# A change to a kernel

A Trainium2 kernel in Tile for eight cores. Each change is traced through the code before it is run; then its result is given, and at the end why.

## The inputs

From the reference program:

~~~python
kernel_name = 'mk_adaln_d2_jaxref_r8_508d01'
~~~

The reference program's inputs, by name, type and shape, before any split over the cores:

~~~text
L0_attn_x: bfloat16 [32, 256, 128]
L0_attn_Wq: bfloat16 [128, 128]
L0_attn_bq: bfloat16 [128]
L0_attn_Wk: bfloat16 [128, 128]
L0_attn_bk: bfloat16 [128]
L0_attn_Wv: bfloat16 [128, 128]
L0_attn_bv: bfloat16 [128]
L0_attn_Wo: bfloat16 [128, 128]
L0_attn_bo: bfloat16 [128]
L0_attn_slopes: bfloat16 [16]
L0_ffn_router_weight: bfloat16 [128, 16]
L0_ffn_gate_up_proj: bfloat16 [16, 128, 128]
L0_ffn_gate_up_proj_bias: bfloat16 [16, 128]
L0_ffn_down_proj: bfloat16 [16, 64, 128]
L0_ffn_down_proj_bias: bfloat16 [16, 128]
L0_c: bfloat16 [32, 128]
L0_wmod: bfloat16 [128, 768]
L1_attn_W_query: bfloat16 [16, 128, 8]
L1_attn_W_key: bfloat16 [16, 128, 8]
L1_attn_W_val: bfloat16 [16, 128, 8]
L1_attn_W_out: bfloat16 [16, 8, 128]
L1_ffn_router_w: bfloat16 [16, 128]
L1_ffn_Wg: bfloat16 [16, 128, 64]
L1_ffn_Wu: bfloat16 [16, 128, 64]
L1_ffn_Wd: bfloat16 [16, 64, 128]
L1_ffn_Sg: bfloat16 [128, 256]
L1_ffn_Su: bfloat16 [128, 256]
L1_ffn_Sd: bfloat16 [256, 128]
L1_ffn_shared_gate_w: bfloat16 [128, 1]
L1_c: bfloat16 [32, 128]
L1_wmod: bfloat16 [128, 768]
~~~

## The kernel

This version passes the check below.

~~~python
import functools
import math
from contextlib import ExitStack
import numpy as np
import concourse.bass as bass
from concourse import mybir
from concourse.kernels.custom_comms.operand import DstId, remote_transfer
from concourse.libnrt import (
    PhysicalAddress,
    get_dma_mask_from_physical,
    logical_to_physical_core_id,
)
AF = mybir.ActivationFunctionType
ALU = mybir.AluOpType
F32 = mybir.dt.float32
BF = mybir.dt.bfloat16
HF = mybir.dt.float16
RSQ8 = 1.0 / math.sqrt(8.0)
CORES = ("core_a", "core_b", "hbm")
PEF = 0.85
GLIM = 7.0 * 1.702 / (1.0 + math.exp(-7.0 * 1.702))
def input_shard_spec():
    return {
        "L0_attn_x": (CORES, None, None),
        "L0_c": (CORES, None),
        "L1_c": (CORES, None),
    }
@functools.cache
def _route(logical, node_parity):
    rank = logical % 8
    ps = logical_to_physical_core_id(logical, node_parity, trn_type="TRN2")
    pd = logical_to_physical_core_id(logical - rank, node_parity, trn_type="TRN2")
    return rank, PhysicalAddress.from_phys(pd), get_dma_mask_from_physical(ps, pd)
def kernel(tc, ins, outs):
    with ExitStack() as es:
        _body(tc, ins, outs[0], es)
def _body(tc, ins, out, es):
    nc = tc.nc
    V, S, G, T = nc.vector, nc.scalar, nc.gpsimd, nc.tensor
    cst = es.enter_context(tc.sbuf_pool(name="cst", bufs=1))
    wk = es.enter_context(tc.sbuf_pool(name="wk", bufs=2))
    psc = es.enter_context(tc.psum_pool(name="psc", bufs=2))
    pcp = es.enter_context(tc.psum_pool(name="pc", bufs=1))
    pfp = es.enter_context(tc.psum_pool(name="pf", bufs=3))
    drp = es.enter_context(tc.tile_pool(name="dr", bufs=2, space=bass.MemoryType.DRAM))
    def c_tile(shape, dt, name):
        return cst.tile(shape, dt, name=name)
    es.enter_context(tc.manual_schedule(engines={
        mybir.EngineType.PE, mybir.EngineType.DVE, mybir.EngineType.Pool, mybir.EngineType.Activation}))
    def load(dst, src, eng=None):
        (eng or nc.sync).dma_start(out=dst, in_=src)
    x0 = c_tile([128, 8, 128], BF, "x0")
    xr = ins["L0_attn_x"].rearrange("b (p t) d -> p b (t d)", t=2)
    arrive = {}
    def first(key, dst, src):
        load(dst, src)
        arrive[key] = 3.0 + .38 * len(arrive)
    cT = c_tile([128, 2, 4], BF, "cT")
    wm = [c_tile([128, 768], BF, f"wm{l}") for l in range(2)]
    wqkvo = c_tile([128, 4, 128], BF, "wqkvo")
    bq = c_tile([128, 1], BF, "bq")
    bcol = c_tile([128, 1], BF, "bcol")
    bo = c_tile([1, 128], BF, "bo")
    slp = c_tile([128, 16], BF, "slp")
    def first_x(b):
        first(f"x{b}", x0[:, 2 * b:2 * b + 2, :].rearrange("p t d -> p (t d)"), xr[:, b])
    first("c0", cT[:, 0], ins["L0_c"].rearrange("b d -> d b"))
    first_x(0)
    first("Wq", wqkvo[:, 0, :], ins["L0_attn_Wq"][:, :])
    first("wm0", wm[0][:], ins["L0_wmod"][:, :])
    first("Wk", wqkvo[:, 1, :], ins["L0_attn_Wk"][:, :])
    first("bq", bq[:], ins["L0_attn_bq"][:].unsqueeze(1))
    first("Wv", wqkvo[:, 2, :], ins["L0_attn_Wv"][:, :])
    first("slp", slp[:], ins["L0_attn_slopes"][:].partition_broadcast(128))
    first_x(1)
    first_x(2)
    first("Wo", wqkvo[:, 3, :], ins["L0_attn_Wo"][:, :])
    first("bv", bcol[:], ins["L0_attn_bv"][:].unsqueeze(1))
    first("bo", bo[:], ins["L0_attn_bo"][:].unsqueeze(0))
    first_x(3)
    first("c1", cT[:, 1], ins["L1_c"].rearrange("b d -> d b"))
    first("wm1", wm[1][:], ins["L1_wmod"][:, :])
    rwb = [c_tile([128, 16], BF, "rwb0"), c_tile([128, 1], BF, "rwb1")]
    rw = [c_tile([128, 16], F32, "rw0"), c_tile([128, 17], F32, "rw1")]
    load(rwb[0][:], ins["L0_ffn_router_weight"][:, :])
    gu0 = c_tile([128, 16, 128], BF, "gu0")
    load(gu0[:], ins["L0_ffn_gate_up_proj"].rearrange("e d f -> d e f"))
    gbr = c_tile([128, 16, 64], BF, "gbr")
    ubr = c_tile([128, 16, 64], BF, "ubr")
    gub = ins["L0_ffn_gate_up_proj_bias"].rearrange("e (f t) -> t (e f)", t=2)
    wd = [c_tile([128, 8, 128], BF, "wd0"), c_tile([128, 10, 128], BF, "wd1")]
    load(wd[0][:], ins["L0_ffn_down_proj"].rearrange("(c e) f d -> (e f) c d", e=2))
    db = c_tile([128, 128], BF, "db")
    w1 = c_tile([128, 3, 16, 8], BF, "w1")
    for i, n in enumerate(("query", "key", "val")):
        load(w1[:, i], ins["L1_attn_W_" + n].rearrange("h d k -> d h k"))
    w1o = c_tile([128, 128], BF, "w1o")
    load(w1o[:], ins["L1_attn_W_out"].rearrange("h v e -> (h v) e"))
    rw1r = c_tile([16, 128], BF, "rw1r")
    load(rw1r[:], ins["L1_ffn_router_w"][:, :])
    load(rwb[1][:], ins["L1_ffn_shared_gate_w"][:, :])
    wg1 = c_tile([128, 1280], BF, "wg1")
    wu1 = c_tile([128, 1280], BF, "wu1")
    for t, e, s in ((wg1, "Wg", "Sg"), (wu1, "Wu", "Su")):
        load(t[:, 0:1024].rearrange("p (e f) -> p e f", e=16), ins["L1_ffn_" + e].rearrange("e d f -> d e f"))
        load(t[:, 1024:1280], ins["L1_ffn_" + s][:, :])
    load(wd[1][:, 0:8], ins["L1_ffn_Wd"].rearrange("(c e) f d -> (e f) c d", e=2))
    load(wd[1][:, 8:10], ins["L1_ffn_Sd"].rearrange("(c p) d -> p c d", p=128))
    identf = c_tile([128, 128], F32, "identf")
    identh = c_tile([128, 128], HF, "identh")
    identb = c_tile([128, 128], BF, "identb")
    mhalf = c_tile([128, 1], F32, "mhalf")
    hmask = c_tile([128, 4], F32, "hmask")
    kpi = c_tile([128, 2], mybir.dt.int32, "kpi")
    ones2 = c_tile([128, 256], BF, "ones2")
    kp = c_tile([128, 2], F32, "kp")
    vx = [[c_tile([128, 2, 16, 10], BF if l == 0 else HF, f"vx{l}{b}") for b in range(4)] for l in range(2)]
    ev = [c_tile([128, 7, 256 * n], BF, f"ev{k}") for k, n in enumerate((2, 1, 1))]
    x1 = [c_tile([128, 8, 128], F32, f"x1_{l}") for l in range(2)]
    x2 = [c_tile([128, 8, 128], F32, "x2"), c_tile([128, 8, 128], BF, "y")]
    xin = [x0, x2[0]]
    now = [0.0]
    free = {"V": 0.0, "G": 0.0, "T": 0.0, "S": 0.0}
    psum_free = [0.0, 0.0, 0.0]
    ready_list = []
    LAT = 0.1
    class Task:
        def __init__(self, fn, eng, cost, deps=(), prio=0, al=False, fr=False, gcost=0.0, lat=0.0):
            self.fn, self.eng, self.cost, self.deps, self.prio = fn, eng, cost * (PEF if eng == "T" else 1.0), [x for x in deps if x is not None], prio
            self.al, self.fr, self.gcost, self.lat, self.end = al, fr, gcost, lat, None
            ready_list.append(self)
        def ok(self):
            t = now[0]
            for x in self.deps:
                if x.end is None or x.end + (x.lat if x.eng == self.eng else max(x.lat, LAT)) > t + 1e-9:
                    return False
            return not self.al or min(psum_free) <= t
        def emit(self, eng=None):
            eng = eng or self.eng
            cost = self.gcost if (self.eng in "XN" and eng == "G") else self.cost
            if self.al:
                psum_free[psum_free.index(min(psum_free))] = 1e9
            self.fn(eng) if self.eng in "XN" else self.fn()
            self.end = max(now[0], free[eng]) + cost
            free[eng] = self.end
            if self.fr:
                psum_free[psum_free.index(1e9)] = self.end + LAT
            if self in ready_list:
                ready_list.remove(self)
    def pick(eng):
        if free[eng] > now[0] + 1e-9:
            return
        own = [x for x in ready_list if (x.eng == eng or (eng == "V" and x.eng == "N")) and x.ok()]
        if own:
            return min(own, key=lambda x: x.prio).emit(eng)
        if eng in "VG":
            both = [x for x in ready_list if x.eng == "X" and x.ok()]
            if eng == "G":
                ahead = [x.prio for x in ready_list if x.eng in "VN" and x.ok()]
                both += [x for x in ready_list if x.eng == "N" and x.ok() and sum(p < x.prio for p in ahead) >= 3]
            if both:
                min(both, key=lambda x: x.prio).emit(eng)
    def engine(e):
        return V if e == "V" else G
    def ln_tasks(src, t0, l, k, dst, dep, prio):
        box = {}
        def stats():
            sv = wk.tile([128, 2, 6], F32, name="st", bufs=4)
            mv = box["mv"] = wk.tile([128, 2, 2], F32, name="mv", bufs=4)
            for t in range(2):
                V.bn_stats(sv[:, t, :], src[:, t0 + t, :])
            for t in range(2):
                V.bn_aggr(mv[:, t, :], sv[:, t, :])
        def rstd():
            rs = box["rs"] = wk.tile([128, 2], F32, name="rs", bufs=4)
            G.tensor_scalar(rs[:], box["mv"][:, :, 1], 1e-5, None, ALU.add)
            G.tensor_tensor(rs[:], rs[:], mhalf[:, 0:1].to_broadcast([128, 2]), ALU.pow)
        def norm(e):
            xn = box["xn"] = wk.tile([128, 2, 128], F32 if k else HF, name=f"xn{k}", bufs=3)
            for t in range(2):
                engine(e).tensor_scalar(xn[:, t, :], src[:, t0 + t, :], box["mv"][:, t, 0:1], box["rs"][:, t:t + 1],
                                        ALU.subtract, ALU.mult)
        def tr():
            box["pm"] = pfp.tile([128, 2, 128], F32 if k else HF, name="m_ln", tag="f")
            for t in range(2):
                T.transpose(box["pm"][:, t, :], box["xn"][:, t, :], (identf if k else identh)[:])
        def ev_():
            bb = t0 // 2
            V.tensor_scalar(dst[:], box["pm"][:].rearrange("p t d -> p (t d)"),
                            modc[l][:, k + 1, bb:bb + 1], modc[l][:, k, bb:bb + 1], ALU.mult, ALU.add)
        x = Task(stats, "V", .7, [dep], prio)
        x = Task(rstd, "G", .95, [x, marks["idn"]], prio - .5)
        x = Task(norm, "N", .5, [x], prio, gcost=1.55)
        x = Task(tr, "T", .34 if k else .22, [x, marks["idn"]], prio, al=True)
        return Task(ev_, "V", .34, [x, marks["modc"][l]], prio, fr=True)
    qk = {}
    def pre_tasks(l, b, dep, prio):
        hT = wk.tile([128, 256], HF, name="hT1", bufs=3)
        qm = wk.tile([128, 4, 256], HF, name="qm", bufs=4)
        kT = wk.tile([128, 256], HF, name="kT", bufs=4)
        box = {}
        x = ln_tasks(xin[l], 2 * b, l, 0, hT, dep, prio)
        def qkm():
            pm = box["qk"] = pfp.tile([128, 2, 256], F32, name="m_qk", tag="f")
            T.matmul(pm[:, 0, :], lhsT=wqT[l], rhs=hT[:], start=True, stop=True)
            T.matmul(pm[:, 1, :], lhsT=wkT[l], rhs=hT[:], start=True, stop=True)
        def qke():
            q = box["q"] = wk.tile([128, 256], HF, name="q", bufs=3)
            if l == 0:
                V.tensor_scalar(q[:], box["qk"][:, 0, :], bqf[:], None, ALU.add)
            else:
                V.tensor_copy(q[:], box["qk"][:, 0, :])
        def kke():
            V.tensor_copy(kT[:], box["qk"][:, 1, :])
        def kv():
            pm = box["kv"] = pfp.tile([128, 256], F32, name="m_v", tag="f")
            for kt in range(2):
                T.matmul(pm[:, 128 * kt:128 + 128 * kt], lhsT=hT[:, 128 * kt:128 * kt + 128], rhs=wvT[l], start=True, stop=True)
        def kve():
            pm = box["kv"]
            dst = vx[l][b][:].rearrange("p k h c -> p (k h) c")[:, :, 0:8]
            src = pm[:].rearrange("p (kh d) -> p kh d", d=8)
            if l == 0 and not exact[0]:
                V.tensor_tensor(dst, src, eb[:].rearrange("p k h -> p (k h)").unsqueeze(2).to_broadcast([128, 32, 8]), ALU.mult)
            else:
                V.tensor_copy(dst, src)
        def fin(half):
            for i in (2 * half, 2 * half + 1):
                V.tensor_scalar(qm[:, i, :], box["q"][:], hmask[:, i:i + 1], None, ALU.mult)
        h = x
        x = Task(qkm, "T", .45, [x] + marks["wqk"][l], prio, al=True)
        y = Task(qke, "V", .4, [x], prio)
        y = Task(kke, "V", .34, [y], prio, fr=True)
        y = Task(lambda: fin(0), "V", .4, [y], prio)
        f1 = Task(lambda: fin(1), "V", .4, [y], prio)
        z = Task(kv, "T", .25, [h] + marks["wv"][l], prio, al=True)
        z = Task(kve, "V", .34, [z], prio, fr=True)
        qk[l, b] = (qm, kT, y, f1, z)
    ctxs = {}
    class Unit:
        def __init__(self, mm, act, mm_cost, act_cost, table, after=None):
            self.mm, self.act, self.mc, self.ac, self.table, self.after = mm, act, mm_cost * PEF, act_cost, table, after
    exact = [False]
    zs = [c_tile([128, 4, 32, 2], F32, f"zs{l}") for l in range(2)]
    zc = c_tile([128, 4, 32, 2], F32, "zc")
    zok = c_tile([128, 2], F32, "zok")
    zbf = c_tile([128, 2], BF, "zbf")
    zall = c_tile([128, 8, 2], BF, "zall")
    zmin = c_tile([128, 1], BF, "zmin")
    zint = c_tile([1, 1], mybir.dt.int32, "zint")
    kcol = c_tile([128, 2, 128], F32, "kcol")
    kci = c_tile([128, 2, 128], mybir.dt.int32, "kci")
    sl8 = c_tile([128, 16], F32, "sl8")
    def range_tasks(l):
        lo, hi = ((2.0 ** -40, 2.0 ** 60), (2.0 ** -60, 2.0 ** 100))[l]
        def rng():
            V.tensor_scalar(zc[:], zs[l][:], lo, hi, ALU.max, ALU.min)
            V.tensor_tensor(zc[:], zc[:], zs[l][:], ALU.is_equal)
            V.tensor_reduce(zok[:, l:l + 1], zc[:].rearrange("p b h c -> p (b h c)"), mybir.AxisListType.X, ALU.min)
            if l == 1:
                V.tensor_copy(zbf[:], zok[:])
        Task(rng, "V", .8, [last_cn[0]], 34.5)
    def units_e(l, b):
        qm, kT, _, _, _ = qk[l, b]
        out = []
        for u in range(8):
            i, jp = u // 2, u % 2
            box = {}
            def mm(i=i, jp=jp, box=box):
                s = box["s"] = psc.tile([128, 2, 2, 256], F32, name="s", tag="sc")
                for kt in range(2):
                    for jj in range(2):
                        j = 2 * jp + jj
                        T.matmul(s[:, jj, kt, :], lhsT=kT[32 * j:32 * j + 32, 128 * kt:128 * kt + 128],
                                 rhs=qm[32 * j:32 * j + 32, i, :], start=True, stop=True, tile_position=(32 * j, 0))
            def act(box=box):
                p = box["p"] = wk.tile([128, 2, 2, 256], BF, name="p", bufs=5)
                S.activation(p[:], box["s"][:], AF.Exp, scale=RSQ8)
            def act_exact(i=i, jp=jp, box=box):
                s = psc.tile([128, 2, 2, 256], F32, name="s", tag="sc")
                for jj in range(2):
                    j = 2 * jp + jj
                    for qt in range(2):
                        T.matmul(s[:, jj, qt, :], lhsT=qm[32 * j:32 * j + 32, i, 128 * qt:128 * qt + 128],
                                 rhs=kT[32 * j:32 * j + 32, :], start=True, stop=True, tile_position=(32 * j, 0))
                st, mx = xst, xmx
                for jj in range(2):
                    h = 4 * (2 * jp + jj) + i
                    for qt in range(2):
                        if l == 0:
                            V.scalar_tensor_tensor(st[:, jj, qt, :], kcol[:].rearrange("p t k -> p (t k)"), sl8[:, h:h + 1], s[:, jj, qt, :], ALU.mult, ALU.add)
                        else:
                            V.tensor_copy(st[:, jj, qt, :], s[:, jj, qt, :])
                V.tensor_reduce(mx[:], st[:].rearrange("p j q k -> p (j q) k"), mybir.AxisListType.X, ALU.max)
                V.tensor_tensor(st[:].rearrange("p j q k -> p (j q) k"), st[:].rearrange("p j q k -> p (j q) k"),
                                mx[:].unsqueeze(2).to_broadcast([128, 4, 256]), ALU.subtract)
                pq = xpq
                S.activation(pq[:], st[:], AF.Exp, scale=RSQ8)
                pt = psc.tile([128, 2, 2, 256], HF, name="s", tag="sc")
                for jj in range(2):
                    for kt in range(2):
                        for qt in range(2):
                            T.transpose(pt[:, jj, kt, 128 * qt:128 * qt + 128], pq[:, jj, qt, 128 * kt:128 * kt + 128], identh[:])
                p = box["p"] = wk.tile([128, 2, 2, 256], BF, name="p", bufs=5)
                V.tensor_copy(p[:], pt[:])
            def pv(i=i, jp=jp, box=box, u=u):
                if u == 0:
                    ctxs[l, b] = pcp.tile([128, 2, 16, 10], F32, name="ctx")
                ctx, p = ctxs[l, b], box["p"]
                for jj in range(2):
                    h = 4 * (2 * jp + jj) + i
                    for qt in range(2):
                        for kt in range(2):
                            T.matmul(ctx[:, qt, h, :], lhsT=p[:, jj, kt, 128 * qt:128 * qt + 128], rhs=vx[l][b][:, kt, h, :],
                                     start=(kt == 0), stop=(kt == 1))
            def after(exp, pv=pv, u=u):
                deps = [exp, qk[l, b][4], last_cn[0] if u == 0 else None]
                x = Task(pv, "T", .2, deps, -900)
                if u == 7:
                    chain(l, b, x)
            if exact[0]:
                mm, act = (lambda: None), act_exact
            out.append(Unit(mm, act, .43, .91, 0, after))
        return out
    last_cn = [None]
    cns = []
    def chain(l, b, pv):
        prio = PRIO[l, b]
        box = {}
        def norm():
            ctx = ctxs[l, b]
            rz = wk.tile([128, 2, 16], F32, name="rz")
            if not exact[0]:
                V.tensor_copy(zs[l][:, b], ctx[:, :, :, 8:10].rearrange("p q h c -> p (q h) c"))
            V.reciprocal(rz[:], ctx[:, :, :, 8])
            cn = box["cn"] = wk.tile([128, 2, 128], HF, name="cn")
            V.tensor_tensor(cn[:].rearrange("p q (h d) -> p (q h) d", h=16), ctx[:].rearrange("p q h c -> p (q h) c")[:, :, 0:8],
                            rz[:].rearrange("p q h -> p (q h)").unsqueeze(2).to_broadcast([128, 32, 8]), ALU.mult)
        def tr():
            box["pm"] = pfp.tile([128, 2, 128], HF, name="m_ct", tag="f")
            for qt in range(2):
                T.transpose(box["pm"][:, qt, :], box["cn"][:, qt, :], identh[:])
        def ce():
            box["cT"] = wk.tile([128, 2, 128], HF, name="cT_")
            V.tensor_copy(box["cT"][:], box["pm"][:])
        def wo():
            pm = box["pm"] = pfp.tile([128, 2, 128], F32, name="m_o", tag="f")
            for qt in range(2):
                T.matmul(pm[:, qt, :], lhsT=box["cT"][:, qt, :], rhs=wog[l][:, b, :], start=True, stop=(l == 1))
                if l == 0:
                    T.matmul(pm[:, qt, :], lhsT=ones2[:, 0:128], rhs=bob[:, b, :], start=False, stop=True)
        def res():
            V.tensor_tensor(x1[l][:, 2 * b:2 * b + 2, :], box["pm"][:], xin[l][:, 2 * b:2 * b + 2, :], ALU.add)
        x = last_cn[0] = Task(norm, "V", .75, [pv], -900)
        cns.append(x)
        if len(cns) in (4, 8) and not exact[0]:
            range_tasks(l)
        x = Task(tr, "T", .25, [x], prio, al=True)
        x = Task(ce, "V", .2, [x], prio, fr=True)
        x = Task(wo, "T", .26, [x, marks["wo", l]], prio, al=True)
        x = Task(res, "V", .34, [x], prio, fr=True)
        route_tasks(l, b, x, prio)
    ff = {}
    def route_tasks(l, b, dep, prio):
        nr = 16 if l == 0 else 17
        hF = wk.tile([128, 256], F32, name="hF", bufs=2)
        hT = wk.tile([128, 256], HF, name="hT2", bufs=4)
        f = ff[l, b] = dict(hT=hT)
        box = {}
        x = ln_tasks(x1[l], 2 * b, l, 2, hF, dep, prio)
        def cast(e):
            engine(e).tensor_copy(hT[:], hF[:])
        f["h"] = Task(cast, "N", .2, [x], prio, gcost=.3)
        def rmm():
            pm = box["pm"] = pfp.tile([128, 2, 17], F32, name="m_r", tag="f")
            for t in range(2):
                T.matmul(pm[:, t, 0:nr], lhsT=hF[:, 128 * t:128 * t + 128], rhs=rw[l][:], start=True, stop=True)
        def top2():
            pm = box["pm"]
            m8 = wk.tile([128, 2, 8], F32, name="m8")
            for t in range(2):
                V.max(m8[:, t, :], pm[:, t, 0:16])
            mask = box["mask"] = wk.tile([128, 2, 17], F32, name="mask", bufs=4)
            ms = wk.tile([128, 2, 1], F32, name="ms")
            V.tensor_tensor(ms[:], m8[:, :, 0:1], m8[:, :, 1:2], ALU.add)
            V.tensor_tensor(mask[:, :, 0:16], pm[:, :, 0:16], m8[:, :, 1:2].to_broadcast([128, 2, 16]), ALU.is_ge)
            d = box["d"] = wk.tile([128, 2, 17], F32, name="d")
            V.scalar_tensor_tensor(d[:, :, 0:16], ms[:].to_broadcast([128, 2, 16]), -0.5, pm[:, :, 0:16], ALU.mult, ALU.add)
            if l == 1:
                V.memset(mask[:, :, 16:17], 1.0)
                V.tensor_scalar(d[:, :, 16:17], pm[:, :, 16:17], 0.5, None, ALU.mult)
        def tanh():
            tt = box["tt"] = wk.tile([128, 2, 17], F32, name="tt")
            S.activation(tt[:, :, 0:nr], box["d"][:, :, 0:nr], AF.Tanh)
        def w2():
            w = box["w"] = wk.tile([128, 2, 17], HF, name="w2")
            V.scalar_tensor_tensor(w[:, :, 0:nr], box["tt"][:, :, 0:nr], 1.0, box["mask"][:, :, 0:nr], ALU.add, ALU.mult)
        def wtr():
            box["pm"] = pfp.tile([17, 2, 128], HF, name="m_wT", tag="f")
            for t in range(2):
                T.transpose(box["pm"][0:nr, t, :], box["w"][:, t, 0:nr], identh[:])
        def wout():
            wT = f["wT"] = wTs[b]
            V.tensor_scalar(wT[0:nr, :], box["pm"][0:nr].rearrange("p t q -> p (t q)"), 0.5, None, ALU.mult)
            wdr = drp.tile([17, 256], HF, name="wdr", bufs=4)
            wb = f["wb"] = wk.tile([128, 9, 256], HF, name="wb", bufs=4)
            load(wdr[0:nr, :], wT[0:nr, :])
            for e in range(2):
                load(wb[64 * e:64 * e + 64, 0:8, :], wdr[e:16:2, :].partition_broadcast(64))
            if l == 1:
                load(wb[:, 8, :], wdr[16, :].partition_broadcast(128))
        x = Task(rmm, "T", .2, [x, marks["rw", l]], prio, al=True)
        x = Task(top2, "V", .7, [x], prio, fr=True)
        x = f["tanh"] = Task(tanh, "S", .2, [x], prio)
        x = Task(w2, "V", .15, [x], prio)
        x = Task(wtr, "T", .2, [x], prio, al=True)
        f["w"] = Task(wout, "V", .2, [x], prio, fr=True, lat=6.2)
    def units_s(l, b):
        nch = 8 if l == 0 else 10
        f = ff[l, b]
        hT = f["hT"]
        f["sg"] = wk.tile([128, 10, 256], HF, name="sg", bufs=4)
        sg = f["sg"]
        f["sunits"] = {}
        out = []
        for c0 in range(0, nch, 4):
            n = min(4, nch - c0)
            box = {}
            def mm(c0=c0, n=n, box=box):
                s = box["s"] = psc.tile([128, 4, 256], F32, name="sgp", tag="sc")
                for k in range(n):
                    c = c0 + k
                    if l == 0:
                        wgt = gu0[:].rearrange("p e (f t) -> p e f t", t=2)[:, 2 * c:2 * c + 2, :, 0]
                        T.matmul(s[:, k, :], lhsT=wgt, rhs=hT[:], start=True, stop=False)
                        T.matmul(s[:, k, :], lhsT=gbr[:, 2 * c:2 * c + 2, :].rearrange("p e f -> p (e f)"), rhs=ones2[:, 0:256], start=False, stop=True)
                    else:
                        T.matmul(s[:, k, :], lhsT=wg1[:, 128 * c:128 * c + 128], rhs=hT[:], start=True, stop=True)
            def act(c0=c0, n=n, box=box):
                S.activation(sg[:, c0:c0 + n, :], box["s"][:, 0:n, :], AF.Silu, scale=(1.702 if l == 0 else 1.0))
            def after(x, c0=c0, n=n):
                for c in range(c0, c0 + n):
                    f["sunits"][c] = x
                if c0 + n == nch:
                    up_tasks(l, b)
            out.append(Unit(mm, act, n * .18 * (2 if l == 0 else 1), .06 + .213 * n, 18, after))
        return out
    def up_tasks(l, b):
        prio = PRIO[l, b]
        nst = 4 if l == 0 else 5
        f = ff[l, b]
        hT, sg = f["hT"], f["sg"]
        act = wk.tile([128, 10, 256], HF, name="act", bufs=3)
        us, gws, ucs, gls = {}, {}, {}, {}
        def glin(k):
            gls[k] = wk.tile([128, 2, 256], HF, name="gl", bufs=3)
            V.tensor_scalar(gls[k][:], sg[:, 2 * k:2 * k + 2, :], GLIM, 1.0 / 1.702, ALU.min, ALU.mult)
        def gate_w(k, e):
            wb = f["wb"]
            cs = slice(2 * k, 2 * k + 2)
            gws[k] = wk.tile([128, 2, 256], HF, name="gw", bufs=6)
            wbs = wb[:, cs, :] if k < 4 else wb[:, 8:9, :].to_broadcast([128, 2, 256])
            engine(e).tensor_tensor(gws[k][:], gls[k][:] if l == 0 else sg[:, cs, :], wbs, ALU.mult)
        def u_mm(k):
            u = us[k] = pfp.tile([128, 2, 256], F32, name="u", tag="f")
            for i in range(2):
                c = 2 * k + i
                if l == 0:
                    wup = gu0[:].rearrange("p e (f t) -> p e f t", t=2)[:, 2 * c:2 * c + 2, :, 1]
                    T.matmul(u[:, i, :], lhsT=wup, rhs=hT[:], start=True, stop=False)
                    T.matmul(u[:, i, :], lhsT=ubr[:, 2 * c:2 * c + 2, :].rearrange("p e f -> p (e f)"), rhs=ones2[:, 0:256], start=False, stop=True)
                else:
                    T.matmul(u[:, i, :], lhsT=wu1[:, 128 * c:128 * c + 128], rhs=hT[:], start=True, stop=True)
        def clip(k):
            ucs[k] = wk.tile([128, 2, 256], HF, name="uc", bufs=4)
            V.tensor_scalar(ucs[k][:], us[k][:], -6.0, 8.0, ALU.max, ALU.min)
        def prod(k):
            V.tensor_tensor(act[:, 2 * k:2 * k + 2, :], us[k][:] if l else ucs[k][:], gws[k][:], ALU.mult)
        ps, cl = [], []
        for k in range(nst):
            su = f["sunits"][2 * k + 1]
            pk = prio + .01 * k
            g = Task(functools.partial(glin, k), "V", .21, [f["w"], su, ps[k - 3] if k >= 3 else None], pk) if l == 0 else None
            g = Task(functools.partial(gate_w, k), "X", .34, [g, f["w"], su], pk, gcost=1.11)
            u = Task(functools.partial(u_mm, k), "T", .78 if l == 0 else .4, [f["w"], f["h"]] + ([ps[k - 2]] if k >= 2 else []) + ([g] if l == 1 else []), pk + .02, al=True)
            if l == 0:
                u = Task(functools.partial(clip, k), "V", .6, [u], pk, fr=True)
                ps.append(Task(functools.partial(prod, k), "V", .34, [u, g], pk))
            else:
                ps.append(Task(functools.partial(prod, k), "V", .61, [u, g], pk, fr=True))
        box = {}
        nch = 2 * nst
        def down(t):
            if t == 0:
                box["pm"] = pfp.tile([128, 2, 128], F32, name="m_d", tag="f")
            pm = box["pm"]
            for c in range(nch):
                T.matmul(pm[:, t, :], lhsT=act[:, c, 128 * t:128 * t + 128], rhs=wd[l][:, c, :], start=(c == 0), stop=(l == 1 and c == nch - 1))
            if l == 0:
                T.matmul(pm[:, t, :], lhsT=f["wT"][:, 128 * t:128 * t + 128], rhs=db[:], start=False, stop=True)
        def dmul():
            tmp = box["tmp"] = wk.tile([128, 2, 128], F32, name="tmp")
            V.tensor_tensor(tmp[:], box["pm"][:], gbs[l][:, b:b + 1, :].to_broadcast([128, 2, 128]), ALU.mult)
        def dadd(e):
            engine(e).tensor_tensor(x2[l][:, 2 * b:2 * b + 2, :], box["tmp"][:], x1[l][:, 2 * b:2 * b + 2, :], ALU.add)
        x = Task(lambda: down(0), "T", .086 * (nch + 1), ps[-3:], prio, al=True)
        x = Task(lambda: down(1), "T", .086 * (nch + 1), [x], prio)
        x = Task(dmul, "V", .34, [x], prio, fr=True)
        x = Task(dadd, "N", .34, [x], prio, gcost=.65)
        if l == 0:
            pre_tasks(1, b, x, prio)
    PRIO = {(l, b): 10 * (4 * l + b) for l in range(2) for b in range(4)}
    PRIO[1, 3] = 35
    class Arrival:
        eng, lat = "Q", 0.0
        def __init__(self, key):
            self.end = arrive[key]
    arrive["rw"] = 20.0
    dma = {k: Arrival(k) for k in arrive}
    def ident():
        G.memset(mhalf[:], -0.5)
        G.memset(identf[:], 1.0)
        G.affine_select(out=identf[:], in_=identf[:], compare_op=ALU.is_equal, fill=0.0, base=0, pattern=[[-1, 128]], channel_multiplier=1)
        G.tensor_copy(identh[:], identf[:])
        G.tensor_copy(identb[:], identf[:])
    def iota():
        G.iota(kpi[:], pattern=[[1, 2]], base=0, channel_multiplier=2)
    def hm():
        V.reduce_sum(hmask[:], identf[:].rearrange("p (j i r) -> p i j r", j=4, i=4), axis=mybir.AxisListType.XY)
        V.memset(ones2[:], 1.0)
    idn = Task(ident, "G", 1.0, [], -990)
    iot = Task(iota, "G", .1, [], -980)
    hmt = Task(hm, "V", .5, [idn], -700)
    modc = [c_tile([128, 4, 4], F32, f"modc{l}") for l in range(2)]
    wog = [c_tile([128, 4, 128], HF, f"wog{l}") for l in range(2)]
    gbs = [c_tile([128, 4, 128], F32, f"gbs{l}") for l in range(2)]
    gaps = [c_tile([4, 256], HF, f"gr_{l}") for l in range(2)]
    sel = c_tile([4, 4, 128], BF, "sel")
    bob = c_tile([128, 4, 128], HF, "bob")
    br = c_tile([1, 128], F32, "br")
    wTs = [c_tile([128, 256], HF, f"wT{b}") for b in range(4)]
    sps = [c_tile([128, 2, 4], BF, f"sp{l}") for l in range(2)]
    wt0 = c_tile([128, 4, 128], BF, "wt0")
    bqf = c_tile([128, 1], F32, "bqf")
    slm = c_tile([128, 16], F32, "slm")
    eb = c_tile([128, 2, 16], F32, "eb")
    wqT = [wt0[:, 0, :], w1[:, 0].rearrange("p h k -> p (h k)")]
    wkT = [wt0[:, 1, :], w1[:, 1].rearrange("p h k -> p (h k)")]
    wvT = [wt0[:, 2, :], w1[:, 2].rearrange("p h k -> p (h k)")]
    woT = [wt0[:, 3, :], w1o[:]]
    def silu_c(l, dep, prio):
        ch = c_tile([128, 4], F32, f"ch{l}")
        th = c_tile([128, 4], F32, f"th{l}")
        sc_ = c_tile([128, 4], F32, f"sc_{l}")
        def split():
            V.scalar_tensor_tensor(sc_[:], th[:], 1.0, ch[:], ALU.add, ALU.mult)
            V.tensor_copy(sps[l][:, 0, :], sc_[:])
            V.tensor_tensor(sps[l][:, 1, :], sc_[:], sps[l][:, 0, :], ALU.subtract)
        x = Task(lambda: V.tensor_scalar(ch[:], cT[:, l], 0.5, None, ALU.mult), "V", .1, [dep], prio)
        x = Task(lambda: S.activation(th[:], ch[:], AF.Tanh), "S", .15, [x], prio)
        return Task(split, "V", .35, [x], prio)
    def mod_cols(l, deps, prio):
        box = {}
        def mm():
            pm = box["pm"] = pfp.tile([128, 4, 4], F32, name="m_mod", tag="f")
            for k, i in enumerate((0, 1, 3, 4)):
                for h in range(2):
                    T.matmul(pm[:, k, :], lhsT=wm[l][:, 128 * i:128 * i + 128], rhs=sps[l][:, h, :], start=(h == 0), stop=(h == 1))
        def evac():
            V.tensor_copy(modc[l][:, 0::2, :], box["pm"][:, 0::2, :])
            V.tensor_scalar(modc[l][:, 1::2, :], box["pm"][:, 1::2, :], 1.0, None, ALU.add)
        x = Task(mm, "T", .3, deps, prio, al=True)
        return Task(evac, "V", .2, [x], prio, fr=True)
    def mod_rows(l, deps, prio):
        box = {}
        s2 = c_tile([4, 256], F32, f"s2_{l}")
        ag = c_tile([4, 256], F32, f"ag_{l}")
        def mm():
            pm = box["pm"] = pfp.tile([4, 2, 128], F32, name="m_g", tag="f")
            for k, i in enumerate((2, 5)):
                for h in range(2):
                    T.matmul(pm[:, k, :], lhsT=sps[l][:, h, :], rhs=wm[l][:, 128 * i:128 * i + 128], start=(h == 0), stop=(h == 1))
        def clamp():
            pmf = box["pm"][:].rearrange("p a b -> p (a b)")
            V.tensor_scalar(s2[:], pmf, 0.0, 0.5, ALU.is_ge, ALU.subtract)
            V.scalar_tensor_tensor(ag[:], s2[:], 4.0, pmf, ALU.mult, ALU.mult)
        def clamp2():
            V.scalar_tensor_tensor(gaps[l][:], ag[:], 0.5, s2[:], ALU.max, ALU.mult)
        x = Task(mm, "T", .5, deps, prio, al=True)
        x = Task(clamp, "V", .75, [x], prio, fr=True)
        return Task(clamp2, "V", .34, [x], prio)
    def fold(l, half, deps, prio):
        bs = slice(2 * half, 2 * half + 2)
        box = {}
        def mm():
            ps = box["ps"] = pfp.tile([128, 2, 256], F32, name="gbc", tag="f")
            for b in range(2):
                T.matmul(ps[:, b, :], lhsT=sel[:, 2 * half + b, :], rhs=gaps[l][:], start=True, stop=True)
        def wo_():
            V.tensor_tensor(wog[l][:, bs], box["ps"][:, :, 0:128], woT[l].unsqueeze(1).to_broadcast([128, 2, 128]), ALU.mult)
        def bo_():
            V.tensor_tensor(bob[0:1, bs], box["ps"][0:1, :, 0:128], br[:].unsqueeze(1).to_broadcast([1, 2, 128]), ALU.mult)
        def gb_():
            V.tensor_copy(gbs[l][:, bs], box["ps"][:, :, 128:256])
        x = Task(mm, "T", .47, deps, prio, al=True)
        x = Task(wo_, "V", .34, [x], prio)
        if l == 0:
            x = Task(bo_, "V", .34, [x], prio)
        Task(gb_, "V", .34, [x], prio, fr=True)
        return x
    def tr_w(lo, hi, deps, prio):
        box = {}
        def mm():
            pm = box["pm"] = pfp.tile([128, hi - lo, 128], BF, name="m_wt", tag="f")
            for i in range(lo, hi):
                T.transpose(pm[:, i - lo, :], wqkvo[:, i, :], identb[:])
        x = Task(mm, "T", .11 * (hi - lo), [idn] + deps, prio, al=True)
        return Task(lambda: V.tensor_copy(wt0[:, lo:hi], box["pm"][:]), "V", .07 + .07 * (hi - lo), [x], prio, fr=True)
    def alibi():
        V.tensor_scalar(slm[:], slp[:], 255.0, 0.0, ALU.mult, ALU.max)
        V.tensor_copy(kp[:], kpi[:])
        V.tensor_copy(bqf[:], bq[:])
        for kt in range(2):
            V.scalar_tensor_tensor(eb[:, kt, :], slp[:], kp[:, kt:kt + 1], slm[:], ALU.mult, ALU.subtract)
    def bo_row():
        box = {}
        def mm():
            pm = box["pm"] = pfp.tile([1, 128], F32, name="m_bo", tag="f")
            T.matmul(pm[:], lhsT=bcol[:], rhs=woT[0], start=True, stop=False)
            T.matmul(pm[:], lhsT=ones2[0:1, 0:1], rhs=bo[:], start=False, stop=True)
        x = Task(mm, "T", .35, [wot, dma["bv"], dma["bo"], hmt], 1.2, al=True)
        return Task(lambda: V.tensor_copy(br[:], box["pm"][:]), "V", .2, [x], 1.2, fr=True)
    def rw_t(prio):
        box = {}
        def mm():
            box["pm"] = pfp.tile([128, 16], BF, name="m_rw", tag="f")
            T.transpose(box["pm"][:], rw1r[:], identb[0:16, 0:16])
        def evac():
            V.tensor_copy(rw[1][:, 0:16], box["pm"][:])
            V.tensor_copy(rw[1][:, 16:17], rwb[1][:])
        x = Task(mm, "T", .15, [idn, dma["rw"]], prio, al=True)
        return Task(evac, "V", .15, [x], prio, fr=True)
    def vones(l, b):
        if l == 0:
            G.tensor_copy(vx[0][b][:, :, :, 8:9], eb[:].unsqueeze(3))
            G.memset(vx[0][b][:, :, :, 9:10], 1.0)
        else:
            G.memset(vx[1][b][:, :, :, 8:10], 1.0)
    def sel_copy():
        G.tensor_copy(sel[:], identf[0:4, 0:4].unsqueeze(2).to_broadcast([4, 4, 128]))
        G.memset(bob[:], 0.0)
    x = silu_c(0, dma["c0"], -950)
    mc0 = mod_cols(0, [x, dma["wm0"]], -950)
    wqkt = tr_w(0, 2, [dma["Wq"], dma["Wk"]], -900)
    wvt = tr_w(2, 3, [dma["Wv"]], -880)
    x = Task(alibi, "V", .5, [dma["slp"], dma["bq"], iot], -890)
    ebt = Task(lambda: S.activation(eb[:], eb[:], AF.Exp), "S", .15, [x], -890)
    marks = {"modc": {0: mc0, 1: None}, "wqk": {0: [wqkt, hmt, x], 1: []}, "wv": {0: [wvt, ebt], 1: []}, "idn": idn}
    for b in range(4):
        Task(functools.partial(vones, 0, b), "G", .3, [ebt], -850 if b == 0 else 1)
        pre_tasks(0, b, dma[f"x{b}"], -880 if b == 0 else b)
    selt = Task(sel_copy, "G", 1.0, [idn], .5)
    wot = tr_w(3, 4, [dma["Wo"]], 1.2)
    br_ = bo_row()
    x = mod_rows(0, [mc0], 1.2)
    x = fold(0, 0, [x, selt, br_], 1.2)
    marks["wo", 0] = fold(0, 1, [x], 1.2)
    marks["rw", 0] = Task(lambda: V.tensor_copy(rw[0][:], rwb[0][:]), "V", .1, [dma["rw"]], 4)
    def pads(b):
        if b == 0:
            G.memset(gbr[:].bitcast(F32), 0.0)
            load(gbr[0:1].rearrange("p e f -> p (e f)"), gub[0:1, :])
        elif b == 1:
            G.memset(ubr[:].bitcast(F32), 0.0)
            G.memset(ubr[0:2], 1.0)
            load(ubr[0:1].rearrange("p e f -> p (e f)"), gub[1:2, :])
        elif b == 2:
            G.memset(db[:], 0.0)
            load(db[0:16, :], ins["L0_ffn_down_proj_bias"][:, :])
    for b in range(3):
        Task(functools.partial(pads, b), "G", (.5, 1.4, .2)[b], [], 1.5)
    for b in range(4):
        Task(functools.partial(G.memset, wTs[b][:], 0.0), "G", .3, [], 2)
    def layer1(dep):
        x = silu_c(1, dep, 4)
        Task(functools.partial(vones, 1, 0), "G", .2, [dep], 5)
        x = marks["modc"][1] = mod_cols(1, [x], 4)
        x = mod_rows(1, [x], 4)
        x = fold(1, 0, [x], 4)
        marks["wo", 1] = fold(1, 1, [x], 4)
        marks["rw", 1] = rw_t(4)
    layer1(qk[0, 3][4])
    for b in range(1, 4):
        Task(functools.partial(vones, 1, b), "G", .2, [], 5)
    for e in ev:
        ef = e[:].bitcast(F32)
        for r in range(7):
            Task(functools.partial(G.memset, ef[:, r, :], 0.0), "G", .22, [], 99)
    outr = out.rearrange("(r b) (p t) d -> p r b (t d)", r=8, t=2)
    def send(cc, ev, k, b0, nb, s0=0):
        src = x2[1][:, 2 * b0:2 * b0 + 2 * nb, :].rearrange("p t d -> p (t d)")
        for arm in tc.SwitchCoreId([mybir.EngineType.Pool], n=256):
            rank, pa0, mask = _route(arm.logical, arm.node_id_4 & 1)
            if rank == 0:
                cc.wait_inc(cc.sems[s0 + k], 7 * 8, acquire=[ev[k][:]])
            else:
                eng = [e for e in range(16) if mask >> e & 1][:8]
                cc.remote_dma_fused([remote_transfer(
                    dst_ids=[DstId(rid=pa0.rid, pnc=pa0.pnc)], dma_engine_mask=sum(1 << e for e in eng),
                    remote_sem=cc.sems[s0 + k].sem, src=src, dst=ev[k][:, rank - 1, :])])
        for b in range(nb):
            load(outr[:, 0, b0 + b], x2[1][:, 2 * (b0 + b):2 * (b0 + b) + 2, :].rearrange("p t d -> p (t d)"), S if b else None)
            load(outr[:, 1:8, b0 + b], ev[k][:, :, 256 * b:256 * b + 256], S if b else None)
    def run():
        todo = [(l, b) for l in range(2) for b in range(4)]
        sdone = set()
        sc_free = [0.0, 0.0]
        cur, queue = None, []
        table = 0
        acts = []
        n_done = 0
        while todo or queue or acts or ready_list:
            t = now[0]
            if min(sc_free) <= t and free["T"] <= t and len(acts) < 2:
                if not queue or (queue[0].table == 0 and len(queue) % 4 == 0):
                    for key, f in ff.items():
                        if key not in sdone and f["h"].end is not None and f["h"].end + LAT <= t:
                            sdone.add(key)
                            queue[:0] = units_s(*key)
                            break
                if (not queue and todo and todo[0] in qk and all(x.end is not None and x.end + LAT <= t for x in qk[todo[0]][2:4])):
                    queue = units_e(*todo.pop(0))
                if queue:
                    un = queue.pop(0)
                    sc_free[sc_free.index(min(sc_free))] = 1e9
                    un.mm()
                    free["T"] = t + un.mc
                    acts.append((un, t + un.mc + LAT))
            if free["S"] <= t:
                small = [x for x in ready_list if x.eng == "S" and x.ok()]
                if small:
                    min(small, key=lambda x: x.prio).emit()
                elif acts and acts[0][1] <= t:
                    un, _ = acts.pop(0)
                    start = max(t, free["S"] + 1.28) if un.table != table else t
                    table = un.table
                    un.act()
                    x = Task(lambda: None, "S", 0.0)
                    ready_list.remove(x)
                    x.end = free["S"] = start + un.ac
                    sc_free[sc_free.index(1e9)] = x.end + LAT
                    un.after(x)
            for k in "TVG":
                pick(k)
            now[0] += .05
    run()
    xst = c_tile([128, 2, 2, 256], F32, "xst")
    xmx = c_tile([128, 4], F32, "xmx")
    xpq = c_tile([128, 2, 2, 256], HF, "xpq")
    ev2 = [c_tile([128, 7, 256 * n], BF, f"ew{k}") for k, n in enumerate((2, 1, 1))]
    cc = es.enter_context(tc.collective(replica_groups=[list(range(8))], shared_outs=[e[:] for e in ev + ev2] + [zall[:]], sems=7))
    cc.wait_entry_barrier(synchronizes=[e[:] for e in ev + ev2] + [zall[:]])
    cc.remote_dma_broadcast_einops(zall[:], zbf[:], remote_sem=cc.sems[6], repeat="R p f -> S p R f")
    send(cc, ev, 0, 0, 2)
    send(cc, ev, 1, 2, 1)
    send(cc, ev, 2, 3, 1)
    cc.wait_inc(cc.sems[6], 16, acquire=[zall[:]])
    V.tensor_reduce(zmin[:], zall[:].rearrange("p r l -> p (r l)"), mybir.AxisListType.X, ALU.min)
    zps = pfp.tile([1, 1], F32, name="m_z", tag="f")
    T.matmul(zps[:], lhsT=zmin[:], rhs=ones2[:, 0:1], start=True, stop=True)
    V.tensor_copy(zint[:], zps[:])
    n_ok = nc.values_load(zint[0:1, 0:1], min_val=0, max_val=128)
    with tc.If(n_ok < 128, preferred_fallthrough_block=False):
        exact[0] = True
        qk.clear()
        ff.clear()
        cns.clear()
        last_cn[0] = None
        for b in range(4):
            G.memset(wTs[b][:], 0.0)
            for l in range(2):
                G.memset(vx[l][b][:, :, :, 8:10], 1.0)
        G.iota(kci[:], pattern=[[1, 2], [2, 128]], base=0, channel_multiplier=0)
        V.tensor_copy(kcol[:], kci[:])
        V.tensor_scalar(sl8[:], slp[:], math.sqrt(8.0), None, ALU.mult)
        for b in range(4):
            pre_tasks(0, b, None, b)
        run()
        for k, (b0, nb) in enumerate(((0, 2), (2, 1), (3, 1))):
            send(cc, ev2, k, b0, nb, 3)
~~~

## The check

Each version is built for the chip and then run in the instruction-level simulator with its race detector on. The run must end, and the outputs must be finite and agree with the reference within bounds. A version can fail by a data race, a semaphore race, a deadlock, NaN or inf, wrong values, a read of memory that it has not written, or a refusal by the build. The simulator fills memory that was never written with NaN and refuses most reads of bytes that still belong to an earlier tile. Tile gives a tile its slot at its first write; tiles of one tag take their slots in the order in which the code first writes them, while other ready work may be reordered; a deadlock over slots is found when the kernel is built.

## Change 1, to the kernel above

~~~diff
--- before.py
+++ after.py
@@ -770,7 +770,7 @@
     T.matmul(zps[:], lhsT=zmin[:], rhs=ones2[:, 0:1], start=True, stop=True)
     V.tensor_copy(zint[:], zps[:])
     n_ok = nc.values_load(zint[0:1, 0:1], min_val=0, max_val=128)
-    with tc.If(n_ok < 128, preferred_fallthrough_block=False):
+    with tc.If(n_ok < 1000, preferred_fallthrough_block=False):
         exact[0] = True
         qk.clear()
         ff.clear()
~~~

### Trace

1. The single hunk alters the constant in `tc.If(n_ok < 128, ...)` to 1000. No buffer, bank, tag, shape or semaphore name changes. What changes is which block executes: the recomputation with `exact[0] = True`, ending in three `send(cc, ev2, k, b0, nb, 3)` calls.

2. Range of the condition. `values_load(..., min_val=0, max_val=128)` bounds `n_ok` to 0..128. With all checks met, each of the 128 entries of `zmin` is 1, the matmul with `ones2[:, 0:1]` gives 128, and 128 < 1000 holds. With any failure the value is smaller and also holds. All eight cores therefore enter the block, so no core waits for a peer that skipped it. Whether the builder objects to an always-true comparison is not shown; none of the printed lines does.

3. Is the block itself built differently? No. Its instructions, pools and slot order are the same Python trace as before, so slot deadlocks and space were already settled when the passing version was built. What is new is that its instructions execute, assuming the drawn inputs met the range test before.

4. Are the exact scores right? `kci` uses pattern `[[1,2],[2,128]]`, giving t + 2k. Column 128t+p of `hT` holds token 2p+t because `xr` splits "(p t)", so the bias index matches the key column. `sl8` is slope·sqrt(8) and Exp uses `scale=RSQ8`, so the exponent is slope·k + qk/sqrt(8) minus the maximum. The sum column of `vx` is reset to 1.0, and `kve` takes the plain copy when `exact[0]`. This agrees with the normal path up to a shift that softmax cancels.

5. PSUM in `act_exact`: `s` has 4 KiB per partition, and `jj` selects one 2 KiB bank. Row tiles j = 2jp and 2jp+1 write different banks, as the Trainium skill's PSUM page requires for different row tiles. Both `qt` writes in a bank share a row tile and none accumulates. `pt` is fp16, 2 KiB, fits one bank, and its transposes use `identh` of the same dtype. The scalar_tensor_tensor instruction has only `s` in PSUM; `kcol` is in SBUF.

6. Stale state: `wTs` are cleared again, so row 16 left by layer 1 is gone before layer 0 multiplies by `db`. `modc`, `wog`, `gbs`, `rw` persist and are not rewritten. The rewrite of `x2[1]` after the first sends is a write after reads by DMAs on a tracked tile; how the remote transfer releases its source is inside the collective helper, which is not printed.

7. Semaphores: the second sends use `cc.sems[3]` to `cc.sems[5]`, each waited to 56 once on rank 0. Seven senders with eight engines each give 7·8 = 56. `cc.sems[6]` is separate. First-round and second-round increments do not mix.

8. Now the buffers `ev2`. Who writes them? On rank 0, the peers do, through `dst=ev[k][:, rank - 1, :]`, and `cc.wait_inc(..., acquire=[ev[k][:]])` orders this. For rank 3, as a middle case, the arm runs only `remote_dma_fused`; it writes rank 0's `ev2[k][:, 2, :]`, not its own.

9. After the arm loop, outside any rank test, `load(outr[:, 1:8, b0 + b], ev[k][:, :, 256 * b:256 * b + 256], ...)` is issued on every core. On ranks 1 to 7 it reads local `ev2[k]`, seven rows of 256 values per partition for each b. Does a line fill those bytes first?

10. For the first set there is one: `for e in ev:` with `functools.partial(G.memset, ef[:, r, :], 0.0)` for r = 0..6. For `ev2 = [c_tile(...)]` no memset is printed, neither at allocation nor in the If block. `wait_entry_barrier(synchronizes=...)` names them, yet nothing printed shows it storing data. `ev2` tiles are fresh `cst` tiles with their own names, so no earlier zeros lie there.

11. Hence on seven cores the first k = 0, b = 0 load, whose destination is that core's `out`, reads never-written SBUF, NaN in the simulator. Before the change this load stood behind an untaken branch. Rank 0 receives proper data. The other ranks' `out` could not match a full reference anyway, so a comparison restricted to rank 0 would leave only the read itself to be objected to.

12. Weighing: arithmetic, banks and semaphores of the forced path look consistent. The unwritten `ev2` read on ranks 1 to 7 happens on every schedule, with NaN in their output as the alternative label. The forecast is a read of unwritten memory; the remaining doubt is whether the check tolerates it on non-root cores.

Verdict before the run: it reads memory that it has not written, or goes out of bounds (chance of passing: 40 in 100).

### Result

The version read memory that it had not written, or went out of bounds.

~~~text
concourse.bass_interp.WorkerFailure: Worker process crashed during simulation: 2 (exit code 1), 3 (exit code 1), 4 (exit code 1), 5 (exit code 1), 6 (exit code 1), 7 (exit code 1), 8 (exit code 1)
Worker 2 raised RuntimeError: Attempt to read data for sbuf tensor ew0_2764 (id: 446) accessed memory that's uninitialized
(The other workers' errors are in this exception's `raised`, and on stderr.)
~~~

## Trying a fix

Steps 9 to 11 already found it: ew0_2764 is ev2[0], read by the output load outside the rank test, and workers 2 to 8 match ranks 1 to 7 if workers count from one. One repair is to zero ew0, ew1 and ew2 ahead of `tc.collective` and wait_entry_barrier, so that peers' later writes to rank 0 survive.

~~~diff
--- before.py
+++ after.py
@@ -759,4 +759,6 @@
     xpq = c_tile([128, 2, 2, 256], HF, "xpq")
     ev2 = [c_tile([128, 7, 256 * n], BF, f"ew{k}") for k, n in enumerate((2, 1, 1))]
+    for e in ev2:
+        G.memset(e[:].bitcast(F32), 0.0)
     cc = es.enter_context(tc.collective(replica_groups=[list(range(8))], shared_outs=[e[:] for e in ev + ev2] + [zall[:]], sems=7))
     cc.wait_entry_barrier(synchronizes=[e[:] for e in ev + ev2] + [zall[:]])
~~~

All seven rows of all three ev2 tiles are written on every core before the barrier that synchronizes them, as the first set is, so the loads find zeros on ranks 1 to 7 and peers' data on rank 0. No space, semaphore or count is added. The remaining doubt is a fault hidden behind the first: the forced block reuses x2[1] and out after the first sends, and its second round had not run to its end. Chance of passing: 82 in 100.

The patched version passed the check.

The run confirms that zeroing the three `ew` tiles before `wait_entry_barrier` closes the unwritten read, and that the forced second round then passes; it was not run on a chip. This cures the fault, since every core now stores defined bytes, and `n_ok < 1000` stays. It adds Pool work ahead of the barrier on all cores. Loads to `outr[:, 1:8, ...]` under the rank test would be another place to mend; no run tried it.

## Why change 1 failed

The deciding rule comes from the check: a `dma_start` may not read SBUF bytes that nothing wrote. The wait cannot help: `cc.wait_inc` on the receive buffers stands only in rank 0's arm, and it declares a count and orders later accesses; it writes no bytes. In the passing kernel the untaken `n_ok < 128` branch shielded the second round's loads, while `for e in ev:` zeroed the first round's tiles.

On a chip (not run) ranks 1 to 7 would store leftover bytes in their own `out`. The passing version stores zeros there, so those rows are likely not compared; rank 0's result is unaffected. Mainly the checker objects.

The trace in hindsight. The forecast before the run of the change was right. Steps 9 and 10 decided it, and step 11 named the first load, k = 0. The counts in step 7 and the banks in step 5 hold when recounted.

Step 3 assumed that the branch was not taken before; the result supports this, since the same load would have failed then. Step 2 left open a builder objection to the constant comparison, and step 6 left the unprinted release of the remote source. The patched version keeps `n_ok < 1000` and passes, so neither stands in the way in this check. The doubt in steps 11 and 12, whether non-root cores are tolerated, is settled too: their unwritten read is refused.

To carry over. When a change makes a rarely taken branch always run, check for each buffer read there which core writes it first, especially a receive buffer filled on one rank but stored to the output by all.
